# A change to a kernel

A Trainium2 kernel in raw Bass. Each change is traced through the code before it is run; then its result is given, and at the end why.

## The inputs

From the reference program:

~~~python
kernel_name = 'mk_prb_d1_jaxref_r8_fd708a'
_drawn_inputs = setup_inputs
def setup_inputs(seed: int=0):
    np.random.seed(seed)
    _w = jnp.asarray
    def _L0_attn_setup():
        import jax, jax.numpy as jnp
        import numpy as np
        N_HEADS = 16
        LOCAL_WINDOW = 64
        ROPE_BASE = 10000.0
        def _rotate_half(x):
            x1 = x[..., 0::2]
            x2 = x[..., 1::2]
            return jnp.stack((-x2, x1), axis=-1).reshape(x.shape)
        def _rope_cache(T, hd, dtype):
            half = hd // 2
            inv_freq = 1.0 / ROPE_BASE ** (jnp.arange(half, dtype=dtype) / half)
            t = jnp.arange(T, dtype=dtype)
            freqs = t[:, None] * inv_freq[None, :]
            cos = jnp.repeat(jnp.cos(freqs), 2, axis=-1)
            sin = jnp.repeat(jnp.sin(freqs), 2, axis=-1)
            return (cos, sin)
        key = jax.random.key(seed)
        k1, k2, k3, k4 = jax.random.split(key, 4)
        B, T, C = (2, 256, 128)
        x = jax.random.normal(k1, (B, T, C), dtype=jnp.float32)
        Wqkv = jax.random.normal(k2, (3 * C, C), dtype=jnp.float32) * 0.02
        Wproj = jax.random.normal(k3, (C, C), dtype=jnp.float32) * 0.02
        bproj = jax.random.normal(k4, (C,), dtype=jnp.float32) * 0.02
        return {'x': x, 'Wqkv': Wqkv, 'Wproj': Wproj, 'bproj': bproj}
    _L0_attn_in = _L0_attn_setup()
    def _L0_ffn_setup():
        import jax, jax.numpy as jnp
        import numpy as np
        NUM_EXPERTS = 8
        TOP_K = 2
        D = 128
        H = 4 * D
        B, S = (4, 256)
        key = jax.random.key(seed)
        ks = jax.random.split(key, 8)
        s = 0.02
        return {'x': jax.random.normal(ks[0], (B, S, D), dtype=jnp.float32), 'gate_w': jax.random.normal(ks[1], (NUM_EXPERTS, D), dtype=jnp.float32) * s, 'gate_b': jnp.zeros((NUM_EXPERTS,), dtype=jnp.float32), 'w1': jax.random.normal(ks[2], (NUM_EXPERTS, D, H), dtype=jnp.float32) * s, 'b1': jnp.zeros((NUM_EXPERTS, H), dtype=jnp.float32), 'w2': jax.random.normal(ks[3], (NUM_EXPERTS, H, D), dtype=jnp.float32) * s, 'b2': jnp.zeros((NUM_EXPERTS, D), dtype=jnp.float32)}
    _L0_ffn_in = _L0_ffn_setup()
    _d = {'L0_attn_x': _L0_attn_in['x'], 'L0_attn_Wqkv': _L0_attn_in['Wqkv'], 'L0_attn_Wproj': _L0_attn_in['Wproj'], 'L0_attn_bproj': _L0_attn_in['bproj'], 'L0_ffn_gate_w': _L0_ffn_in['gate_w'], 'L0_ffn_gate_b': _L0_ffn_in['gate_b'], 'L0_ffn_w1': _L0_ffn_in['w1'], 'L0_ffn_b1': _L0_ffn_in['b1'], 'L0_ffn_w2': _L0_ffn_in['w2'], 'L0_ffn_b2': _L0_ffn_in['b2']}
    _x0 = _d['L0_attn_x']
    _d['L0_attn_x'] = jax.random.normal(jax.random.fold_in(jax.random.key(seed), 1), (32, 256, 128), dtype=_x0.dtype)
    del _x0
    return _d
def setup_inputs(seed=0):
    import zlib
    import numpy as np
    out = dict(_drawn_inputs(seed))
    spreads = {'L0_ffn_gate_b': (0.0, 0.1), 'L0_ffn_b1': (0.0, 0.48), 'L0_ffn_b2': (0.0, 0.1)}
    factors = {'L0_attn_Wqkv': 6.39, 'L0_attn_Wproj': 6.27, 'L0_attn_bproj': 2.773}
    for name, (base, spread) in spreads.items():
        noise = np.random.default_rng([zlib.crc32(name.encode()), seed]).standard_normal(out[name].shape)
        drawn = base * np.exp(spread * noise) if base else spread * noise
        out[name] = jnp.asarray(drawn.astype(out[name].dtype))
    for name, factor in factors.items():
        out[name] = (out[name] * factor).astype(out[name].dtype)
    return out
~~~

## The kernel

This version passes the check below. Parts that the changes do not touch are left out, as marked.

~~~python
import concourse.bass as bass
from concourse import mybir
from contextlib import ExitStack
NT = 64
NP = 32
NU = 4 * NP
NE = 8
SL = 256
NS = 64 + 7
CUT = 16
NW = 4
NV = 2
NQ = 4
GR = (0, 4, 8, 16, 32, 48, 64)
NG = len(GR) - 1
NZ = NS * SL // 1024
AHEAD = 10
FIRST = -21
def schedule():
    order = [("stats", 0), ("norm", 0), ("turn", 0), ("stats", 1), ("norm", 1), ("turn", 1)]
    first = ((), (("less_mid", 15), ("proj", -9)), (), ())
    middle = ((("rope", 20), ("out", -4), ("yT", -8), ("mid", 16)), (("add", 19), ("lo", 15), ("mget", 3)),
# ... lines 23 to 25 left out
    def put(stages, q):
        order.extend((what, (q + d) // 4) for what, d in stages[q % 4] if 0 <= (q + d) // 4 < NP)
    ready, fetched = list(range(NT)), []
    for q in range(FIRST, NU + 11):
# ... lines 30 to 42 left out
        if 0 <= q < NU:
# ... lines 44 to 62 left out
        if 3 <= j < 3 + 10:
            order.extend([("clear", m) for m in (2 * j - 6, 2 * j - 5) if m <= NZ])
        r = j - (2 * (NG - 2) + 1)
        if 0 <= r < 8:
            order.append(("route", r))
        if r == 7:
            for u in range(NT):
                order.extend([("scatter", u, 0), ("scatter", u, 1)])
        if q > 4 * CUT:
            if len(fetched) > 2 and 4 * (fetched[0] // 2) + 11 <= q:
                order.append(("combine", fetched.pop(0)))
            while ready and len(fetched) < 4:
                fetched.append(ready[0])
                order.append(("gather", ready.pop(0)))
    while fetched or ready:
        order.append(("combine", fetched.pop(0)))
        if ready:
            fetched.append(ready[0])
            order.append(("gather", ready.pop(0)))
    return order
def attention_moe_kernel(nc, x, wqkv, wproj, bproj, gate_w, gate_b, w1, b1, w2, b2, cf, cb, out):
    f32 = mybir.dt.float32
    bf16 = mybir.dt.bfloat16
    i32 = mybir.dt.int32
    ALU = mybir.AluOpType
    ACT = mybir.ActivationFunctionType
    AX = mybir.AxisListType
    P = 128
    F = 512
    NEG = -3.0e38
    EPS = 1e-5
    SCALE = 8.0 ** -0.5
    ORDER = schedule()
    SC0, ST0 = 4 * CUT + 1 + AHEAD, 4 * CUT + 1
    Dst = [nc.dram_tensor(f"stack_{i}", (2, 6, P, 256), bf16).ap() for i in range(3)]
    Md = nc.dram_tensor("maxima", (2, 3 * 32, P), bf16).ap()
    Xs = nc.dram_tensor("slots_x", (NS * SL, P), f32).ap()
    Ys = nc.dram_tensor("slots_y", (NS * SL, P), f32).ap()
    ctx = ExitStack()
    with ctx:
        def sb(name, shape, dt=f32):
            return ctx.enter_context(nc.sbuf_tensor(name, shape, dt))
        xr = sb("xr", [P, NT, P])
        xn = sb("xn", [P, NT, P])
# ... lines 107 to 112 left out
        cf_s = sb("cf_s", [P, 128 + 1024 + 8 + NS])
        cb_s = sb("cb_s", [P, 7 * 128], bf16)
        identf = cf_s[:, 0:128]
# ... lines 116 to 119 left out
        identb = cb_s[:, 0:128]
# ... lines 121 to 125 left out
        onesb = cb_s[:, 768:896]
        bst = sb("bst", [P, 4, 6])
        mv = sb("mv", [P, NT, 2])
        nw = sb("nw", [P, 2, NT])
        nb = sb("nb", [P, NT])
        rs = sb("rs", [P, NT])
# ... lines 132 to 135 left out
        QK = sb("QK", [P, NQ, 2, 8 * 256], bf16)
        V = sb("V", [P, NV, 3, 8, 48])
# ... lines 138 to 141 left out
        PT = sb("PT", [P, 2, 1024])
# ... lines 143 to 146 left out
        wv_ = xn[:, 0:8 * NW, :].rearrange("p (n a b) c -> p n a (b c)", n=NW, a=2)
        w1b, w2b = wv_[:, :, 0, :], wv_[:, :, 1, :]
        b1b = sb("b1b", [P, NW, 4])
        b2b = xn[:, 32:32 + NW, :]
        tmp = sb("tmp", [P, 4, F])
        xs = xn[:, 36:44, :].rearrange("p (n a) c -> p n a c", a=2)
        xsT = xn[:, 44:50, :].rearrange("p (n a) c -> p n (a c)", a=2)
        hb = sb("hb", [P, 2, 4, SL])
        yb = xn[:, 50:54, :].rearrange("p (n a) c -> p n a c", a=2)
        G = sb("G", [P, NT * NE])
        t1, t2, tot, inc_ = (tmp[:, i, :] for i in range(4))
        zer = hb[:, 0, :, :].rearrange("p a b -> p (a b)")
        oh1 = hb[:, 1, 0:2, :].rearrange("p a b -> p (a b)")
        oh2 = hb[:, 1, 2:4, :].rearrange("p a b -> p (a b)")
        cb_f = hb[:, 1, :, :].rearrange("p a b -> p (a b)")[:, 0:896]
# ... lines 162 to 164 left out
        ix = sb("ix", [P, NT])
        pe_ = sb("pe_", [P, NT])
        pw = sb("pw", [P, 2, NT])
        pof = sb("pof", [P, 2, NT])
        pos = sb("pos", [P, 2, NT], i32)
        c8 = sb("c8", [P, 6, NE])
        ones8 = sb("ones8", [P, NT])
        te = sb("te", [P, 2, NS])
        tei = sb("tei", [P, NS], i32)
        g1 = xn[:, 54:62, :].rearrange("p (n a) c -> p n a c", a=2)
        o1 = sb("o1", [P, 2, P])
        o2 = sb("o2", [P, 2, P])
        ps = ctx.enter_context(nc.psum_tensor("ps", [P, 8, 512], f32))
        def semaphore(name):
            return ctx.enter_context(nc.semaphore(name))
        d_c, d_k, d_z = (semaphore(n) for n in ("d_c", "d_k", "d_z"))
        d_x = [semaphore(f"d_x{g}") for g in range(NG)]
        d_sc = [semaphore(f"d_sc{i}") for i in range(2)]
        d_w = [semaphore(f"d_w{i}") for i in range(3)]
        d_r = [semaphore(f"d_r{i}") for i in range(NQ)]
        d_m = [semaphore(f"d_m{i}") for i in range(2)]
        d_v = [semaphore(f"d_v{i}") for i in range(2)]
        d_e = [semaphore(f"d_e{i}") for i in range(4)]
        d_ew = [semaphore(f"d_ew{i}") for i in range(NW)]
        d_ey = [semaphore(f"d_ey{i}") for i in range(2)]
        d_g = [semaphore(f"d_g{i}") for i in range(4)]
        d_o = [semaphore(f"d_o{i}") for i in range(2)]
        e_xt, e_gate, e_rt, e_qk, e_v, e_split, e_sc, e_mt, e_st = (semaphore("e_" + n) for n in (
            "xt", "gate", "route", "qk", "values", "split", "scores", "maxT", "scoresT"))
        e_pv, e_ot, e_yt, e_pr, e_xs, e_up, e_dn = (semaphore("e_" + n) for n in (
            "pv", "outT", "yT", "proj", "slotT", "up", "down"))
        v_init, v_bst, v_stat, v_nrm, v_xn, v_gate, v_rt, v_rs = (semaphore("v_" + n) for n in (
            "init", "bnstats", "stat", "norm", "xn", "gate", "route", "slots"))
        v_rb, v_rc, v_mx, v_ms, v_rd, v_ys, v_att = (semaphore("v_" + n) for n in (
            "rope_b", "rope", "max", "msplit", "recip", "y", "attention"))
        v_xs, v_y, v_c1, v_c2 = (semaphore("v_" + n) for n in ("slotT", "expert", "comb1", "comb2"))
        a_xn, a_xt, a_px, a_v, a_split, a_mt = (semaphore("a_" + n) for n in (
            "xn", "xnT", "gate_exp", "v", "split", "maxT"))
        a_exp, a_os, a_yt, a_gel = (semaphore("a_" + n) for n in ("exp", "out", "yT", "gelu"))
        p_init, p_cb, p_nrm, p_b = (semaphore("p_" + n) for n in ("init", "const", "norm", "bias"))
        block = ctx.enter_context(nc.Block())
        LOADS_C = 5 * 16
        LOADS_K = 3 * 16
        ROUTED_POS, ROUTED_TE = 26, 34
        PNRM = 14
        xv = x.rearrange("(t p) c -> p t c", p=P)
        zv = Xs[0:NZ * 1024, :].rearrange("(n p j) c -> n p (j c)", p=P, j=8)
        def xn_ready(u):
            return (v_xn, u + 1) if u < 8 else (a_xn, u - 7)
        def v3(t):
            return t[:].rearrange("p (t e) -> p t e", e=NE)
        def b64(ap):
            return ap.unsqueeze(1).broadcast_to((P, NT, NE))
        def b8(ap):
            return ap.unsqueeze(2).broadcast_to((P, NT, NE))
        def qk_rows(i, g, n, s, hh, c0, w):
            return QK[64 * g:64 * g + n, s, i, hh * 256 + c0:hh * 256 + c0 + w]
        @block.sync
        def _(e):
            for g in range(NG):
                e.dma_start(xr[:, GR[g]:GR[g + 1], :], xv[:, GR[g]:GR[g + 1], :]).then_inc(d_x[g], 16)
            for what, *a in ORDER:
# ... lines 227 to 238 left out
                elif what == "load":
# ... lines 240 to 242 left out
                    e.wait_ge(p_init, 4)
                    if b >= NQ:
                        e.wait_ge(e_st, 4 * (b - NQ) + 4)
                    for i in range(2):
                        Dv = Dst[b % 3][i].rearrange("s (d h) t -> (s d) (h t)", h=16)
# ... lines 248 to 250 left out
                elif what == "clear":
                    n = a[0]
                    rows = min(1024, NS * SL - n * 1024)
                    o = zv[n] if n < NZ else Xs[NZ * 1024:NS * SL, :].rearrange("(p j) c -> p (j c)", p=P)
                    e.wait_ge(v_init, 1)
                    e.dma_start(o, zer[:, 0:rows]).then_inc(d_z, 16)
                elif what == "eload":
                    i = a[0]
                    if i == 0:
                        e.wait_ge(d_sc[0], 16 * NT)
                        e.wait_ge(d_sc[1], 16 * NT)
                    if i >= 4:
                        e.wait_ge(e_xs, i - 3)
                    e.dma_start(xs[:, i % 4, :, :], Xs[i * SL:(i + 1) * SL, :].rearrange(
                        "(s p) c -> p s c", p=P)).then_inc(d_e[i % 4], 16)
                elif what == "wload":
# ... lines 267 to 279 left out
                    if i >= NW:
                        e.wait_ge(a_gel, 4 * (i - NW) + 4)
                    e.dma_start(b1b[:, s, :], b1[bass.ds(v, 1), :].rearrange("a (p c) -> p (a c)", c=4)).then_inc(
                        d_ew[s], 16)
                    if i >= NW:
                        e.wait_ge(v_y, i - NW + 1)
                    e.dma_start(b2b[:, s, :], b2[bass.ds(v, 1), :].broadcast_to((P, P))).then_inc(d_ew[s], 16)
                elif what == "down":
                    i = a[0]
                    e.wait_ge(v_y, i + 1)
                    e.dma_start(Ys[i * SL:(i + 1) * SL, :].rearrange("(s p) c -> p s c", p=P),
                                yb[:, i % 2, :, :]).then_inc(d_ey[i % 2], 16)
                elif what == "combine":
                    u = a[0]
                    e.wait_ge(v_c2, u + 1)
                    e.dma_start(out[u * P:(u + 1) * P, :], o2[:, u % 2, :]).then_inc(d_o[u % 2], 16)
            e.wait_ge(d_o[0], 16 * NT // 2)
            e.wait_ge(d_o[1], 16 * NT // 2)
        @block.tensor
        def _(e):
            b4, b5, b6, b7 = [], [], [], []
            for what, *a in ORDER:
                if what == "turn":
                    for u0 in range(GR[a[0]], GR[a[0] + 1], 4):
                        q = u0 // 4
                        B = 4 if q % 2 else 7
# ... lines 306 to 308 left out
                        for j in range(4):
                            e.wait_ge(*xn_ready(u0 + j))
                            k = e.transpose(ps[:, B, j * P:(j + 1) * P], xn[:, u0 + j, :], identf)
                        k.then_inc(e_xt, 1)
# ... lines 313 to 354 left out
                elif what in ("less_hi", "less_mid"):
                    b = a[0]
                    m = 0 if what == "less_hi" else 1
                    e.wait_ge(a_split, 3 * b + m + 1)
# ... lines 359 to 401 left out
                elif what == "scoresT":
# ... lines 403 to 407 left out
                    else:
                        e.wait_ge(v_gate, NG)
                        e.wait_ge(v_rt, 18)
                    if a[0] == ST0:
                        e.wait_ge(a_gel, 4 * NS)
                    for blk in range(2) if t == 0 else (None,):
                        for g in range(2):
# ... lines 415 to 477 left out
                elif what == "etr":
# ... lines 479 to 482 left out
                    for j in range(2):
                        k = e.transpose(ps[:, 7, j * P:(j + 1) * P], xs[:, i % 4, j, :], identf)
# ... lines 485 to 501 left out
                elif what == "down":
# ... lines 503 to 514 left out
                    if s:
                        b5 = [(v_y, i + 1)]
                    else:
                        b4 = [(v_y, i + 1)]
        @block.vector
        def _(e):
            nrm = 0
            e.memset(zer[:], 0.0).then_inc(v_init, 1)
            for what, *a in ORDER:
# ... lines 524 to 534 left out
                elif what == "norm":
# ... lines 536 to 561 left out
                    for u in range(u0, u1):
                        e.tensor_scalar(xn[:, u, :], xr[:, u, :], mv[:, u, 0:1], rs[:, u:u + 1], ALU.subtract,
                                        ALU.mult).then_inc(v_xn, 1)
                elif what == "gates":
                    g = a[0]
# ... lines 567 to 572 left out
                elif what == "route":
                    part = a[0]
                    if part == 0:
                        e.wait_ge(v_gate, NG)
                        e.wait_ge(p_cb, 1)
                        e.tensor_scalar(c8[:, 5, :], iota8, -8.0, None, ALU.add).then_inc(v_rt, 1)
                        e.reduce_max(m1[:], v3(G), AX.X).then_inc(v_rt, 1)
                        e.wait_ge(v_rt, 2)
                        e.tensor_tensor(v3(t1), v3(G), b8(m1[:]), ALU.is_equal).then_inc(v_rt, 1)
                        e.wait_ge(v_rt, 3)
                        e.scalar_tensor_tensor(out=v3(t1), in0=v3(t1), scalar=-8.0, in1=b64(iota8), op0=ALU.mult,
                                               op1=ALU.add).then_inc(v_rt, 1)
                    elif part == 1:
                        e.wait_ge(v_rt, 4)
                        e.tensor_reduce(ix[:], v3(t1), AX.X, ALU.min).then_inc(v_rt, 1)
                        e.wait_ge(v_rt, 5)
                        e.tensor_tensor(v3(oh1), b64(c8[:, 5, :]), b8(ix[:]), ALU.is_equal).then_inc(v_rt, 1)
# ... lines 590 to 608 left out
                    elif part == 4:
# ... lines 610 to 615 left out
                        e.wait_ge(v_rt, 16)
                        e.tensor_tensor(pw[:, 1, :], pe_[:], pw[:, 0, :], ALU.mult).then_inc(v_rt, 1)
                        e.wait_ge(e_rt, 2)
                        e.tensor_copy(tot[:], ps[:, 3, :]).then_inc(v_rt, 1)
                        e.wait_ge(v_rt, 18)
                        e.wait_ge(p_init, 5)
# ... lines 622 to 714 left out
                elif what == "residual":
                    b = a[0]
                    e.wait_ge(e_pr, b + 1)
                    e.tensor_tensor(xr[:, 2 * b:2 * b + 2, :], ps[:, 7, 256:512].rearrange("p (t c) -> p t c", t=2),
                                    xr[:, 2 * b:2 * b + 2, :], ALU.add).then_inc(v_att, 1)
                elif what == "etr":
                    i = a[0]
                    e.wait_ge(e_xs, i + 1)
                    if i >= 3:
                        e.wait_ge(e_up, 2 * (i - 3) + 2)
                    e.tensor_copy(xsT[:, i % 3, :], ps[:, 7, 0:SL]).then_inc(v_xs, 1)
                elif what == "down":
                    i = a[0]
                    s = i % 2
                    e.wait_ge(e_dn, i + 1)
                    e.wait_ge(p_b, i + 1)
                    if i >= 2:
                        e.wait_ge(d_ey[s], 16 * (i // 2))
                    e.tensor_tensor(yb[:, s, :, :], ps[:, 4 + s, 0:SL].rearrange("p (j d) -> p j d", j=2),
                                    b2b[:, i % NW, :].unsqueeze(1).broadcast_to((P, 2, P)), ALU.add).then_inc(v_y, 1)
                elif what == "combine":
                    u = a[0]
                    s = u % 2
                    e.wait_ge(d_g[u % 4], 32 * (u // 4 + 1))
                    e.wait_ge(v_att, u // 2 + 1)
                    if u >= 2:
                        e.wait_ge(v_c2, u - 1)
                    e.scalar_tensor_tensor(out=o1[:, s, :], in0=g1[:, u % 4, 0, :], scalar=pw[:, 0, u:u + 1],
                                           in1=xr[:, u, :], op0=ALU.mult, op1=ALU.add).then_inc(v_c1, 1)
                    e.wait_ge(v_c1, u + 1)
                    if u >= 2:
                        e.wait_ge(d_o[s], 16 * (u // 2))
                    e.scalar_tensor_tensor(out=o2[:, s, :], in0=g1[:, u % 4, 1, :], scalar=pw[:, 1, u:u + 1],
                                           in1=o1[:, s, :], op0=ALU.mult, op1=ALU.add).then_inc(v_c2, 1)
        @block.scalar
        def _(e):
# ... lines 751 to 757 left out
            for what, *a in ORDER:
                if what == "apply":
                    g = a[0]
                    e.wait_ge(p_nrm, PNRM * (g - 1))
                    for u in range(GR[g], GR[g + 1]):
                        e.activation(xn[:, u, :], xr[:, u, :], ACT.Identity, bias=nb[:, u:u + 1],
                                     scale=rs[:, u:u + 1]).then_inc(a_xn, 1)
                elif what == "turn":
                    for u0 in range(GR[a[0]], GR[a[0] + 1], 4):
# ... lines 767 to 839 left out
        def _(e):
            e.memset(V[:].rearrange("p a w n s -> p (a w n s)"), 0.0).then_inc(p_init, 1)
            e.wait_ge(p_init, 1)
            e.memset(V[:].rearrange("p a w n (c s) -> p (a w n) c s", s=16)[:, :, 0:3:2, 8:9], 1.0).then_inc(p_init, 1)
            e.wait_ge(p_init, 2)
            e.memset(QK[32:64, :, 1, :], 1.0).then_inc(p_init, 1)
            e.wait_ge(p_init, 3)
            e.memset(QK[96:128, :, 1, :], 1.0).then_inc(p_init, 1)
            e.wait_ge(p_init, 4)
            e.memset(ones8[:], 1.0).then_inc(p_init, 1)
            e.wait_ge(p_init, 5)
            e.wait_ge(d_k, LOADS_K)
            e.tensor_copy(cb_s[:], cb_f).then_inc(p_cb, 1)
            for what, *a in ORDER:
                if what == "norm" and a[0] >= 2:
# ... lines 855 to 870 left out
                    e.tensor_tensor(n1, n2, b_, ALU.mult).then_inc(p_nrm, 1)
                    e.wait_ge(p_nrm, k + 1)
                    e.tensor_scalar(n1, n1, -1.0, 0.0, ALU.mult, ALU.add).then_inc(p_nrm, 1)
                elif what == "scatter":
                    u, n = a
                    if u == 0:
                        e.wait_ge(v_rt, ROUTED_POS)
                        e.wait_ge(d_z, 16 * (NZ + 1))
                        e.wait_ge(v_xn, 8)
                    if u >= 8:
                        e.wait_ge(a_xn, u - 7)
                    e.indirect_dma_start(out=Xs, out_offset=bass.IndirectOffsetOnAxis(ap=pos[:, n, u:u + 1], axis=0),
                                         in_=xn[:, u, :], in_offset=None).then_inc(d_sc[n], 16)
                elif what == "wload":
                    i = a[0]
                    s = i % NW
                    e.wait_ge(d_ew[s], 64 * (i // NW + 1))
                    e.wait_ge(d_k, LOADS_K)
                    e.tensor_tensor(b2b[:, s, :], b2b[:, s, :], bp_s[:], ALU.add).then_inc(p_b, 1)
                elif what == "gather":
                    u = a[0]
                    if u == 0:
                        e.wait_ge(d_ey[0], 16 * ((NS + 1) // 2))
                        e.wait_ge(d_ey[1], 16 * (NS // 2))
                    if u >= 4:
                        e.wait_ge(v_c2, u - 3)
                    for n in range(2):
                        e.indirect_dma_start(out=g1[:, u % 4, n, :], out_offset=None, in_=Ys,
                                             in_offset=bass.IndirectOffsetOnAxis(ap=pos[:, n, u:u + 1], axis=0)
                                             ).then_inc(d_g[u % 4], 16)
def _constants():
    import numpy as np
    half = 4
    inv = (1.0 / np.float32(10000.0) ** (np.arange(half, dtype=np.float32) / np.float32(half))).astype(np.float32)
    fr = (np.arange(256, dtype=np.float32)[:, None] * inv[None, :]).astype(np.float32)
    cos, sin = np.cos(fr).astype(np.float32), np.sin(fr).astype(np.float32)
    d = np.arange(8)
    sign = np.where(d % 2 == 0, -1.0, 1.0).astype(np.float32)
    C = np.repeat(cos[:, d // 2], 16, axis=1)
    S = np.repeat(sin[:, d // 2] * sign, 16, axis=1)
    C = np.concatenate([C, C], 1).reshape(2, 128, 256).transpose(1, 0, 2).reshape(128, 512)
    S = np.concatenate([S, S], 1).reshape(2, 128, 256).transpose(1, 0, 2).reshape(128, 512)
    one = np.ones((128, 1), np.float32)
    cf = np.concatenate([np.eye(128, dtype=np.float32), C, S, one * np.arange(8, dtype=np.float32),
                         one * (256.0 * np.arange(71, dtype=np.float32))], 1)
    bad = -3.0e38
    r = np.arange(128)
    row, col = r[:, None] % 64, r[None, :] % 64
    behind = np.where(col < row, bad, 0.0)
    ahead = np.where(col > row, bad, 0.0)
    own = r[None, :] < 64
    win = np.where(own, behind, ahead)
    win0 = np.where(own, ahead, bad)
    up = (r[:, None] < r[None, :]).astype(np.float32)
    cb = np.concatenate([np.eye(128), -np.eye(128), row == col, win, win0, up, np.ones((128, 128))], 1).astype(np.float32)
    return np.ascontiguousarray(cf.astype(np.float32)), np.ascontiguousarray(cb)
def kernel(**inputs):
# ... lines 928 to 942 left out
    args = [nc.dram_tensor(k, a.shape, _mybir.dt.from_np(a.dtype), kind="ExternalInput").ap()
            for k, a in arrays.items()]
    o = nc.dram_tensor("out_0", (8192, 128), _mybir.dt.float32, kind="ExternalOutput").ap()
# ... lines 946 to 949 left out
~~~

## The check

Each version is built for the chip and then run in the instruction-level simulator with its race detector on. The run must end, and the outputs must be finite and agree with the reference within bounds. A version can fail by a data race, a semaphore race, a deadlock, NaN or inf, wrong values, a read of memory that it has not written, or a refusal by the build. The simulator fills memory that was never written with NaN and refuses most reads of bytes that still belong to an earlier tile.

## Change 1, to the kernel above

~~~diff
--- before.py
+++ after.py
@@ -7,13 +7,15 @@
 NE = 8
 SL = 256
 NS = 64 + 7
-CUT = 16
+CUT = 27
 NW = 4
 NV = 2
 NQ = 4
-GR = (0, 4, 8, 16, 32, 48, 64)
+GR = (0, 4, 8, 16, 24, 32, 40, 48, 56, 64)
 NG = len(GR) - 1
-NZ = NS * SL // 1024
+W = 132
+NZ = 22
+NF = 16
 AHEAD = 10
 FIRST = -21
 def schedule():
@@ -25,7 +27,8 @@
             (("load", 13), ("qk", 21), ("turn_y", -7), ("less_hi", 17)))
     def put(stages, q):
         order.extend((what, (q + d) // 4) for what, d in stages[q % 4] if 0 <= (q + d) // 4 < NP)
-    ready, fetched = list(range(NT)), []
+    moved, done = 0, 0
+    routed = 2 * (NG - 2) + 1 + 8 + FIRST
     for q in range(FIRST, NU + 11):
         j = q - FIRST
         if q == 4 * CUT + 1:
@@ -40,6 +43,7 @@
                 if i + 1 < NS:
                     order.append(("up", i + 1))
                 order.append(("down", i))
+            order.extend([("fetch", b) for b in range(NF)])
         if 0 <= q < NU:
             order.append(("scoresT", q))
         put(first, q)
@@ -60,25 +64,24 @@
                 order.append(("gates", g - 1))
             else:
                 order.extend([("gates", 0), ("gates", 1)])
-        if 3 <= j < 3 + 10:
-            order.extend([("clear", m) for m in (2 * j - 6, 2 * j - 5) if m <= NZ])
-        r = j - (2 * (NG - 2) + 1)
+        if 0 <= j < 11:
+            order.extend([("clear", 2 * j), ("clear", 2 * j + 1)])
+        r = q - routed + 8
         if 0 <= r < 8:
             order.append(("route", r))
-        if r == 7:
-            for u in range(NT):
-                order.extend([("scatter", u, 0), ("scatter", u, 1)])
-        if q > 4 * CUT:
-            if len(fetched) > 2 and 4 * (fetched[0] // 2) + 11 <= q:
-                order.append(("combine", fetched.pop(0)))
-            while ready and len(fetched) < 4:
-                fetched.append(ready[0])
-                order.append(("gather", ready.pop(0)))
-    while fetched or ready:
-        order.append(("combine", fetched.pop(0)))
-        if ready:
-            fetched.append(ready[0])
-            order.append(("gather", ready.pop(0)))
+        while moved < 2 * NT and moved * (4 * CUT - routed) < 2 * NT * (q - routed):
+            order.append(("scatter", moved // 2, moved % 2, q + AHEAD))
+            moved += 1
+        if q > 4 * CUT + 2:
+            for k in range(done, min(NP, 2 * (q - 4 * CUT - 2))):
+                order.append(("combine", k))
+                done = k + 1
+                if k + NF < NP:
+                    order.append(("fetch", k + NF))
+                if (CUT + k) % NP < CUT:
+                    order.append(("store", (CUT + k) % NP))
+            if (q - 10) % 4 == 0 and CUT <= (q - 10) // 4 < NP:
+                order.append(("store", (q - 10) // 4))
     return order
 def attention_moe_kernel(nc, x, wqkv, wproj, bproj, gate_w, gate_b, w1, b1, w2, b2, cf, cb, out):
     f32 = mybir.dt.float32
@@ -96,27 +99,29 @@
     SC0, ST0 = 4 * CUT + 1 + AHEAD, 4 * CUT + 1
     Dst = [nc.dram_tensor(f"stack_{i}", (2, 6, P, 256), bf16).ap() for i in range(3)]
     Md = nc.dram_tensor("maxima", (2, 3 * 32, P), bf16).ap()
-    Xs = nc.dram_tensor("slots_x", (NS * SL, P), f32).ap()
-    Ys = nc.dram_tensor("slots_y", (NS * SL, P), f32).ap()
+    Xs = nc.dram_tensor("slots_x", (NS * SL, W), f32).ap()
+    Ys = nc.dram_tensor("chosen_y", (2 * (NT * 128 + 1), P), f32).ap()
     ctx = ExitStack()
     with ctx:
         def sb(name, shape, dt=f32):
             return ctx.enter_context(nc.sbuf_tensor(name, shape, dt))
         xr = sb("xr", [P, NT, P])
-        xn = sb("xn", [P, NT, P])
+        xflat = sb("xn", [P, NT * W])
+        xn = xflat[:].rearrange("p (t c) -> p t c", c=W)
         xnT = sb("xnT", [P, NT * P])
         wq_s = sb("wq_s", [P, 384])
         wp_s = sb("wp_s", [P, P])
         gw_s = sb("gw_s", [P, NE])
         bp_s = sb("bp_s", [P, P])
         gb_s = sb("gb_s", [P, NE])
-        cf_s = sb("cf_s", [P, 128 + 1024 + 8 + NS])
+        cf_s = sb("cf_s", [P, 128 + 1024 + 8 + NS + NT])
         cb_s = sb("cb_s", [P, 7 * 128], bf16)
         identf = cf_s[:, 0:128]
         cosT = cf_s[:, 128:640]
         sinT = cf_s[:, 640:1152]
         iota8 = cf_s[:, 1152:1160]
         starts = cf_s[:, 1160:1160 + NS]
+        first_row = cf_s[:, 1160 + NS:1160 + NS + NT]
         identb = cb_s[:, 0:128]
         minus = cb_s[:, 128:256]
         unit = cb_s[:, 256:384]
@@ -144,15 +149,16 @@
         rd = sb("rd", [P, 32])
         ys = sb("ys", [P, 256])
         yT = sb("yT", [P, 256])
-        wv_ = xn[:, 0:8 * NW, :].rearrange("p (n a b) c -> p n a (b c)", n=NW, a=2)
+        wv_ = xflat[:, 0:1024 * NW].rearrange("p (n a c) -> p n a c", n=NW, a=2)
         w1b, w2b = wv_[:, :, 0, :], wv_[:, :, 1, :]
         b1b = sb("b1b", [P, NW, 4])
-        b2b = xn[:, 32:32 + NW, :]
+        b2b = xflat[:, 4096:4608].rearrange("p (n c) -> p n c", n=NW)
         tmp = sb("tmp", [P, 4, F])
-        xs = xn[:, 36:44, :].rearrange("p (n a) c -> p n a c", a=2)
-        xsT = xn[:, 44:50, :].rearrange("p (n a) c -> p n (a c)", a=2)
+        xs = xflat[:, 4608:4608 + 8 * W].rearrange("p (n a c) -> p n a c", n=4, a=2)
+        xsT = xflat[:, 5664:6432].rearrange("p (n c) -> p n c", n=3)
         hb = sb("hb", [P, 2, 4, SL])
-        yb = xn[:, 50:54, :].rearrange("p (n a) c -> p n a c", a=2)
+        yb = xflat[:, 6432:7456].rearrange("p (n a c) -> p n a c", n=4, a=2)
+        gy = xflat[:, 0:NF * 512].rearrange("p (n t a c) -> p n t a c", n=NF, t=2, a=2)
         G = sb("G", [P, NT * NE])
         t1, t2, tot, inc_ = (tmp[:, i, :] for i in range(4))
         zer = hb[:, 0, :, :].rearrange("p a b -> p (a b)")
@@ -171,9 +177,9 @@
         ones8 = sb("ones8", [P, NT])
         te = sb("te", [P, 2, NS])
         tei = sb("tei", [P, NS], i32)
-        g1 = xn[:, 54:62, :].rearrange("p (n a) c -> p n a c", a=2)
-        o1 = sb("o1", [P, 2, P])
-        o2 = sb("o2", [P, 2, P])
+        to = sb("to", [P, 4, 2], i32)
+        eq = sb("eq", [P, 2, 2])
+        wt = sb("wt", [P, 4, 2])
         ps = ctx.enter_context(nc.psum_tensor("ps", [P, 8, 512], f32))
         def semaphore(name):
             return ctx.enter_context(nc.semaphore(name))
@@ -186,9 +192,9 @@
         d_v = [semaphore(f"d_v{i}") for i in range(2)]
         d_e = [semaphore(f"d_e{i}") for i in range(4)]
         d_ew = [semaphore(f"d_ew{i}") for i in range(NW)]
-        d_ey = [semaphore(f"d_ey{i}") for i in range(2)]
-        d_g = [semaphore(f"d_g{i}") for i in range(4)]
-        d_o = [semaphore(f"d_o{i}") for i in range(2)]
+        d_ey = [semaphore(f"d_ey{i}") for i in range(4)]
+        d_g = [semaphore(f"d_g{i}") for i in range(NF)]
+        d_o, d_one = semaphore("d_o"), semaphore("d_one")
         e_xt, e_gate, e_rt, e_qk, e_v, e_split, e_sc, e_mt, e_st = (semaphore("e_" + n) for n in (
             "xt", "gate", "route", "qk", "values", "split", "scores", "maxT", "scoresT"))
         e_pv, e_ot, e_yt, e_pr, e_xs, e_up, e_dn = (semaphore("e_" + n) for n in (
@@ -197,20 +203,27 @@
             "init", "bnstats", "stat", "norm", "xn", "gate", "route", "slots"))
         v_rb, v_rc, v_mx, v_ms, v_rd, v_ys, v_att = (semaphore("v_" + n) for n in (
             "rope_b", "rope", "max", "msplit", "recip", "y", "attention"))
-        v_xs, v_y, v_c1, v_c2 = (semaphore("v_" + n) for n in ("slotT", "expert", "comb1", "comb2"))
+        v_xs, v_to, v_wt, v_y, v_row, v_cmb = (semaphore("v_" + n) for n in (
+            "slotT", "slot_row", "slot_weight", "expert", "row", "combine"))
         a_xn, a_xt, a_px, a_v, a_split, a_mt = (semaphore("a_" + n) for n in (
             "xn", "xnT", "gate_exp", "v", "split", "maxT"))
         a_exp, a_os, a_yt, a_gel = (semaphore("a_" + n) for n in ("exp", "out", "yT", "gelu"))
-        p_init, p_cb, p_nrm, p_b = (semaphore("p_" + n) for n in ("init", "const", "norm", "bias"))
+        p_init, p_cb, p_nrm, p_xn, p_b, p_cmb = (semaphore("p_" + n) for n in (
+            "init", "const", "norm", "xn", "bias", "combine"))
         block = ctx.enter_context(nc.Block())
         LOADS_C = 5 * 16
         LOADS_K = 3 * 16
         ROUTED_POS, ROUTED_TE = 26, 34
         PNRM = 14
         xv = x.rearrange("(t p) c -> p t c", p=P)
-        zv = Xs[0:NZ * 1024, :].rearrange("(n p j) c -> n p (j c)", p=P, j=8)
+        zv = Xs.rearrange("(p j) c -> p (j c)", p=P).rearrange("p (n f) -> n p f", n=NZ)
+        ZF = NS * SL // P * W // NZ
+        yv = Ys[2:, :].rearrange("(t p a) c -> p t a c", p=P, a=2)
+        ov_ = out.rearrange("(t p) c -> p t c", p=P)
         def xn_ready(u):
-            return (v_xn, u + 1) if u < 8 else (a_xn, u - 7)
+            if u < 8:
+                return v_xn, u + 1
+            return (p_xn, 4 * (u // 8 - 1) + u % 8 + 1) if u % 8 < 4 else (a_xn, 4 * (u // 8 - 1) + u % 8 - 3)
         def v3(t):
             return t[:].rearrange("p (t e) -> p t e", e=NE)
         def b64(ap):
@@ -240,7 +253,6 @@
                     b = a[0]
                     s = b % NQ
                     e.wait_ge(d_w[b % 3], 96 * (b // 3 + 1))
-                    e.wait_ge(p_init, 4)
                     if b >= NQ:
                         e.wait_ge(e_st, 4 * (b - NQ) + 4)
                     for i in range(2):
@@ -249,11 +261,8 @@
                             e.dma_start(QK[64 * g:64 * g + 48, s, i, :],
                                         Dv[:, g * 2048:(g + 1) * 2048]).then_inc(d_r[s], 16)
                 elif what == "clear":
-                    n = a[0]
-                    rows = min(1024, NS * SL - n * 1024)
-                    o = zv[n] if n < NZ else Xs[NZ * 1024:NS * SL, :].rearrange("(p j) c -> p (j c)", p=P)
                     e.wait_ge(v_init, 1)
-                    e.dma_start(o, zer[:, 0:rows]).then_inc(d_z, 16)
+                    e.dma_start(zv[a[0]], zer[:, 0:ZF]).then_inc(d_z, 16)
                 elif what == "eload":
                     i = a[0]
                     if i == 0:
@@ -261,6 +270,7 @@
                         e.wait_ge(d_sc[1], 16 * NT)
                     if i >= 4:
                         e.wait_ge(e_xs, i - 3)
+                        e.wait_ge(v_wt, i - 3)
                     e.dma_start(xs[:, i % 4, :, :], Xs[i * SL:(i + 1) * SL, :].rearrange(
                         "(s p) c -> p s c", p=P)).then_inc(d_e[i % 4], 16)
                 elif what == "wload":
@@ -282,19 +292,23 @@
                     e.dma_start(b1b[:, s, :], b1[bass.ds(v, 1), :].rearrange("a (p c) -> p (a c)", c=4)).then_inc(
                         d_ew[s], 16)
                     if i >= NW:
-                        e.wait_ge(v_y, i - NW + 1)
+                        e.wait_ge(v_y, 3 * (i - NW) + 1)
                     e.dma_start(b2b[:, s, :], b2[bass.ds(v, 1), :].broadcast_to((P, P))).then_inc(d_ew[s], 16)
-                elif what == "down":
-                    i = a[0]
-                    e.wait_ge(v_y, i + 1)
-                    e.dma_start(Ys[i * SL:(i + 1) * SL, :].rearrange("(s p) c -> p s c", p=P),
-                                yb[:, i % 2, :, :]).then_inc(d_ey[i % 2], 16)
-                elif what == "combine":
-                    u = a[0]
-                    e.wait_ge(v_c2, u + 1)
-                    e.dma_start(out[u * P:(u + 1) * P, :], o2[:, u % 2, :]).then_inc(d_o[u % 2], 16)
-            e.wait_ge(d_o[0], 16 * NT // 2)
-            e.wait_ge(d_o[1], 16 * NT // 2)
+                elif what == "fetch":
+                    k = a[0]
+                    b = (CUT + k) % NP
+                    if k == 0:
+                        for i in range(4):
+                            e.wait_ge(d_ey[i], 32 * ((NS - i + 3) // 4))
+                    if k >= NF:
+                        e.wait_ge(v_cmb, k - NF + 1)
+                    e.dma_start(gy[:, k % NF, :, :, :], yv[:, 2 * b:2 * b + 2, :, :]).then_inc(d_g[k % NF], 16)
+                elif what == "store":
+                    b = a[0]
+                    e.wait_ge(v_cmb, (b - CUT) % NP + 1)
+                    e.wait_ge(v_att, b + 1)
+                    e.dma_start(ov_[:, 2 * b:2 * b + 2, :], xr[:, 2 * b:2 * b + 2, :]).then_inc(d_o, 16)
+            e.wait_ge(d_o, 16 * NP)
         @block.tensor
         def _(e):
             b4, b5, b6, b7 = [], [], [], []
@@ -308,7 +322,7 @@
                             e.wait_ge(sem, v)
                         for j in range(4):
                             e.wait_ge(*xn_ready(u0 + j))
-                            k = e.transpose(ps[:, B, j * P:(j + 1) * P], xn[:, u0 + j, :], identf)
+                            k = e.transpose(ps[:, B, j * P:(j + 1) * P], xn[:, u0 + j, 0:P], identf)
                         k.then_inc(e_xt, 1)
                         if B == 4:
                             b4 = [(a_xt, q + 1)]
@@ -355,6 +369,7 @@
                 elif what in ("less_hi", "less_mid"):
                     b = a[0]
                     m = 0 if what == "less_hi" else 1
+                    e.wait_ge(p_cb, 1)
                     e.wait_ge(a_split, 3 * b + m + 1)
                     e.matmul(ps[:, 6, :].rearrange("p (a t) -> p a t", a=2), minus, sp[:, b % 2, :, m, :], start=False,
                              stop=m == 1, skip_group_check=True).then_inc(e_split, 1)
@@ -408,6 +423,7 @@
                     else:
                         e.wait_ge(v_gate, NG)
                         e.wait_ge(v_rt, 18)
+                        e.wait_ge(d_one, 32 * NQ)
                     if a[0] == ST0:
                         e.wait_ge(a_gel, 4 * NS)
                     for blk in range(2) if t == 0 else (None,):
@@ -481,7 +497,7 @@
                         e.wait_ge(sem, v)
                     e.wait_ge(d_e[i % 4], 16 * (i // 4 + 1))
                     for j in range(2):
-                        k = e.transpose(ps[:, 7, j * P:(j + 1) * P], xs[:, i % 4, j, :], identf)
+                        k = e.transpose(ps[:, 7, j * P:(j + 1) * P], xs[:, i % 4, j, 0:P], identf)
                     k.then_inc(e_xs, 1)
                     b7 = [(v_xs, i + 1)]
                 elif what == "up":
@@ -513,9 +529,9 @@
                                          skip_group_check=True)
                     k.then_inc(e_dn, 1)
                     if s:
-                        b5 = [(v_y, i + 1)]
+                        b5 = [(v_y, 3 * i + 1)]
                     else:
-                        b4 = [(v_y, i + 1)]
+                        b4 = [(v_y, 3 * i + 1)]
         @block.vector
         def _(e):
             nrm = 0
@@ -560,7 +576,7 @@
                         nrm += 4
                     e.wait_ge(v_nrm, nrm)
                     for u in range(u0, u1):
-                        e.tensor_scalar(xn[:, u, :], xr[:, u, :], mv[:, u, 0:1], rs[:, u:u + 1], ALU.subtract,
+                        e.tensor_scalar(xn[:, u, 0:P], xr[:, u, :], mv[:, u, 0:1], rs[:, u:u + 1], ALU.subtract,
                                         ALU.mult).then_inc(v_xn, 1)
                 elif what == "gates":
                     g = a[0]
@@ -575,6 +591,7 @@
                     if part == 0:
                         e.wait_ge(v_gate, NG)
                         e.wait_ge(p_cb, 1)
+                        e.tensor_copy(xn[:, :, P], first_row).then_inc(v_row, 1)
                         e.tensor_scalar(c8[:, 5, :], iota8, -8.0, None, ALU.add).then_inc(v_rt, 1)
                         e.reduce_max(m1[:], v3(G), AX.X).then_inc(v_rt, 1)
                         e.wait_ge(v_rt, 2)
@@ -586,6 +603,7 @@
                         e.wait_ge(v_rt, 4)
                         e.tensor_reduce(ix[:], v3(t1), AX.X, ALU.min).then_inc(v_rt, 1)
                         e.wait_ge(v_rt, 5)
+                        e.tensor_scalar(xn[:, :, P + 1], ix[:], 8.0, None, ALU.add).then_inc(v_row, 1)
                         e.tensor_tensor(v3(oh1), b64(c8[:, 5, :]), b8(ix[:]), ALU.is_equal).then_inc(v_rt, 1)
                         e.wait_ge(v_rt, 6)
                         e.scalar_tensor_tensor(out=v3(t2), in0=v3(oh1), scalar=NEG, in1=v3(G), op0=ALU.mult,
@@ -615,10 +633,13 @@
                         e.reciprocal(pw[:, 0, :], m1[:]).then_inc(v_rt, 1)
                         e.wait_ge(v_rt, 16)
                         e.tensor_tensor(pw[:, 1, :], pe_[:], pw[:, 0, :], ALU.mult).then_inc(v_rt, 1)
+                        e.wait_ge(v_rt, 17)
+                        e.tensor_copy(xn[:, :, P + 3], pw[:, 1, :]).then_inc(v_row, 1)
+                        e.tensor_tensor(xn[:, :, P + 2], pw[:, 0, :], pw[:, 1, :], ALU.subtract).then_inc(v_row, 1)
                         e.wait_ge(e_rt, 2)
                         e.tensor_copy(tot[:], ps[:, 3, :]).then_inc(v_rt, 1)
                         e.wait_ge(v_rt, 18)
-                        e.wait_ge(p_init, 5)
+                        e.wait_ge(p_init, 3)
                         for ex in range(NE):
                             k = e.tensor_tensor_scan(v3(inc_)[:, :, ex], ones8[:], v3(tot)[:, :, ex], 0.0, ALU.mult,
                                                      ALU.add)
@@ -715,6 +736,8 @@
                 elif what == "residual":
                     b = a[0]
                     e.wait_ge(e_pr, b + 1)
+                    if b >= CUT:
+                        e.wait_ge(v_cmb, b - CUT + 1)
                     e.tensor_tensor(xr[:, 2 * b:2 * b + 2, :], ps[:, 7, 256:512].rearrange("p (t c) -> p t c", t=2),
                                     xr[:, 2 * b:2 * b + 2, :], ALU.add).then_inc(v_att, 1)
                 elif what == "etr":
@@ -723,29 +746,37 @@
                     if i >= 3:
                         e.wait_ge(e_up, 2 * (i - 3) + 2)
                     e.tensor_copy(xsT[:, i % 3, :], ps[:, 7, 0:SL]).then_inc(v_xs, 1)
+                    if i >= 4:
+                        e.wait_ge(d_ey[i % 4], 32 * (i // 4))
+                    first, r = eq[:, i % 2, :], xs[:, i % 4, :, :]
+                    e.tensor_scalar(first, r[:, :, P + 1], te[:, (NE - 2) % 2, i:i + 1], None,
+                                    ALU.is_equal).then_inc(v_to, 1)
+                    e.wait_ge(v_to, 3 * i + 1)
+                    e.tensor_tensor(to[:, i % 4, :], first, r[:, :, P], ALU.add).then_inc(v_to, 1)
+                    e.tensor_tensor(first, first, r[:, :, P + 2], ALU.mult).then_inc(v_to, 1)
+                    e.wait_ge(v_to, 3 * i + 3)
+                    e.tensor_tensor(wt[:, i % 4, :], first, r[:, :, P + 3], ALU.add).then_inc(v_wt, 1)
                 elif what == "down":
                     i = a[0]
                     s = i % 2
                     e.wait_ge(e_dn, i + 1)
                     e.wait_ge(p_b, i + 1)
-                    if i >= 2:
-                        e.wait_ge(d_ey[s], 16 * (i // 2))
-                    e.tensor_tensor(yb[:, s, :, :], ps[:, 4 + s, 0:SL].rearrange("p (j d) -> p j d", j=2),
+                    if i >= 4:
+                        e.wait_ge(d_ey[i % 4], 32 * (i // 4))
+                    e.tensor_tensor(yb[:, i % 4, :, :], ps[:, 4 + s, 0:SL].rearrange("p (j d) -> p j d", j=2),
                                     b2b[:, i % NW, :].unsqueeze(1).broadcast_to((P, 2, P)), ALU.add).then_inc(v_y, 1)
+                    e.wait_ge(v_y, 3 * i + 1)
+                    e.wait_ge(v_wt, i + 1)
+                    for j in range(2):
+                        e.tensor_scalar(yb[:, i % 4, j, :], yb[:, i % 4, j, :], wt[:, i % 4, j:j + 1], None,
+                                        ALU.mult).then_inc(v_y, 1)
                 elif what == "combine":
-                    u = a[0]
-                    s = u % 2
-                    e.wait_ge(d_g[u % 4], 32 * (u // 4 + 1))
-                    e.wait_ge(v_att, u // 2 + 1)
-                    if u >= 2:
-                        e.wait_ge(v_c2, u - 1)
-                    e.scalar_tensor_tensor(out=o1[:, s, :], in0=g1[:, u % 4, 0, :], scalar=pw[:, 0, u:u + 1],
-                                           in1=xr[:, u, :], op0=ALU.mult, op1=ALU.add).then_inc(v_c1, 1)
-                    e.wait_ge(v_c1, u + 1)
-                    if u >= 2:
-                        e.wait_ge(d_o[s], 16 * (u // 2))
-                    e.scalar_tensor_tensor(out=o2[:, s, :], in0=g1[:, u % 4, 1, :], scalar=pw[:, 1, u:u + 1],
-                                           in1=o1[:, s, :], op0=ALU.mult, op1=ALU.add).then_inc(v_c2, 1)
+                    b = (CUT + a[0]) % NP
+                    e.wait_ge(p_cmb, a[0] + 1)
+                    if b < CUT:
+                        e.wait_ge(v_att, b + 1)
+                    e.tensor_tensor(xr[:, 2 * b:2 * b + 2, :], xr[:, 2 * b:2 * b + 2, :], gy[:, a[0] % NF, :, 0, :],
+                                    ALU.add).then_inc(v_cmb, 1)
         @block.scalar
         def _(e):
             for o, i in ((cf_s[:, 0:128], cf[:, 0:128]), (gw_s[:], gate_w), (wq_s[:], wqkv),
@@ -755,12 +786,17 @@
                 e.dma_start(o, i).then_inc(d_k, 16)
             e.wait_ge(v_init, 1)
             e.activation(PT[:, 0, 0:8], zer[:, 0:8], ACT.Exp)
+            e.wait_ge(p_cb, 1)
+            for n in range(NQ):
+                for g in range(2):
+                    e.dma_start(QK[64 * g + 48:64 * g + 51, n, 1, :].rearrange("p (r c) -> p r c", c=P),
+                                onesb[0:3, :].unsqueeze(1).broadcast_to((3, 16, P))).then_inc(d_one, 16)
             for what, *a in ORDER:
                 if what == "apply":
                     g = a[0]
                     e.wait_ge(p_nrm, PNRM * (g - 1))
-                    for u in range(GR[g], GR[g + 1]):
-                        e.activation(xn[:, u, :], xr[:, u, :], ACT.Identity, bias=nb[:, u:u + 1],
+                    for u in range(GR[g] + 4, GR[g + 1]):
+                        e.activation(xn[:, u, 0:P], xr[:, u, :], ACT.Identity, bias=nb[:, u:u + 1],
                                      scale=rs[:, u:u + 1]).then_inc(a_xn, 1)
                 elif what == "turn":
                     for u0 in range(GR[a[0]], GR[a[0] + 1], 4):
@@ -838,18 +874,13 @@
                                      bias=b1b[:, i % NW, c:c + 1]).then_inc(a_gel, 1)
         @block.gpsimd
         def _(e):
+            e.wait_ge(d_k, LOADS_K)
+            e.tensor_copy(cb_s[:], cb_f).then_inc(p_cb, 1)
             e.memset(V[:].rearrange("p a w n s -> p (a w n s)"), 0.0).then_inc(p_init, 1)
             e.wait_ge(p_init, 1)
             e.memset(V[:].rearrange("p a w n (c s) -> p (a w n) c s", s=16)[:, :, 0:3:2, 8:9], 1.0).then_inc(p_init, 1)
             e.wait_ge(p_init, 2)
-            e.memset(QK[32:64, :, 1, :], 1.0).then_inc(p_init, 1)
-            e.wait_ge(p_init, 3)
-            e.memset(QK[96:128, :, 1, :], 1.0).then_inc(p_init, 1)
-            e.wait_ge(p_init, 4)
             e.memset(ones8[:], 1.0).then_inc(p_init, 1)
-            e.wait_ge(p_init, 5)
-            e.wait_ge(d_k, LOADS_K)
-            e.tensor_copy(cb_s[:], cb_f).then_inc(p_cb, 1)
             for what, *a in ORDER:
                 if what == "norm" and a[0] >= 2:
                     g = a[0]
@@ -871,33 +902,41 @@
                     e.tensor_tensor(n1, n2, b_, ALU.mult).then_inc(p_nrm, 1)
                     e.wait_ge(p_nrm, k + 1)
                     e.tensor_scalar(n1, n1, -1.0, 0.0, ALU.mult, ALU.add).then_inc(p_nrm, 1)
+                elif what == "apply":
+                    g = a[0]
+                    e.wait_ge(p_nrm, PNRM * (g - 1))
+                    for u in range(GR[g], GR[g] + 4):
+                        e.tensor_scalar(xn[:, u, 0:P], xr[:, u, :], mv[:, u, 0:1], rs[:, u:u + 1], ALU.subtract,
+                                        ALU.mult).then_inc(p_xn, 1)
                 elif what == "scatter":
-                    u, n = a
+                    u, n, unit_ = a
                     if u == 0:
                         e.wait_ge(v_rt, ROUTED_POS)
-                        e.wait_ge(d_z, 16 * (NZ + 1))
+                        e.wait_ge(v_row, 4)
+                        e.wait_ge(d_z, 16 * NZ)
                         e.wait_ge(v_xn, 8)
-                    if u >= 8:
-                        e.wait_ge(a_xn, u - 7)
+                        e.wait_ge(a_xn, 4 * (NG - 2))
+                        e.wait_ge(p_xn, 4 * (NG - 2))
+                    if n == 0 or u % 2:
+                        e.wait_ge(v_mx, min(unit_, NU))
                     e.indirect_dma_start(out=Xs, out_offset=bass.IndirectOffsetOnAxis(ap=pos[:, n, u:u + 1], axis=0),
                                          in_=xn[:, u, :], in_offset=None).then_inc(d_sc[n], 16)
+                elif what == "down":
+                    i = a[0]
+                    e.wait_ge(v_y, 3 * i + 3)
+                    for j in range(2):
+                        e.indirect_dma_start(out=Ys, out_offset=bass.IndirectOffsetOnAxis(ap=to[:, i % 4, j:j + 1], axis=0),
+                                             in_=yb[:, i % 4, j, :], in_offset=None).then_inc(d_ey[i % 4], 16)
+                elif what == "combine":
+                    n = a[0] % NF
+                    e.wait_ge(d_g[n], 16 * (a[0] // NF + 1))
+                    e.tensor_tensor(gy[:, n, :, 0, :], gy[:, n, :, 0, :], gy[:, n, :, 1, :], ALU.add).then_inc(p_cmb, 1)
                 elif what == "wload":
                     i = a[0]
                     s = i % NW
                     e.wait_ge(d_ew[s], 64 * (i // NW + 1))
                     e.wait_ge(d_k, LOADS_K)
                     e.tensor_tensor(b2b[:, s, :], b2b[:, s, :], bp_s[:], ALU.add).then_inc(p_b, 1)
-                elif what == "gather":
-                    u = a[0]
-                    if u == 0:
-                        e.wait_ge(d_ey[0], 16 * ((NS + 1) // 2))
-                        e.wait_ge(d_ey[1], 16 * (NS // 2))
-                    if u >= 4:
-                        e.wait_ge(v_c2, u - 3)
-                    for n in range(2):
-                        e.indirect_dma_start(out=g1[:, u % 4, n, :], out_offset=None, in_=Ys,
-                                             in_offset=bass.IndirectOffsetOnAxis(ap=pos[:, n, u:u + 1], axis=0)
-                                             ).then_inc(d_g[u % 4], 16)
 def _constants():
     import numpy as np
     half = 4
@@ -912,7 +951,8 @@
     S = np.concatenate([S, S], 1).reshape(2, 128, 256).transpose(1, 0, 2).reshape(128, 512)
     one = np.ones((128, 1), np.float32)
     cf = np.concatenate([np.eye(128, dtype=np.float32), C, S, one * np.arange(8, dtype=np.float32),
-                         one * (256.0 * np.arange(71, dtype=np.float32))], 1)
+                         one * (256.0 * np.arange(71, dtype=np.float32)),
+                         2.0 * (np.arange(64)[None, :] * 128 + np.arange(128)[:, None] + 1)], 1)
     bad = -3.0e38
     r = np.arange(128)
     row, col = r[:, None] % 64, r[None, :] % 64
~~~

### Trace

1. Hunks in order.
   - `CUT` 16 to 27, `GR` to 9 groups, `W=132`, `NZ=22`, `NF=16`.
   - `schedule`: spread scatters, `fetch`, `combine` per block, `store`.
   - `Xs` rows widen to 132; `Ys` becomes `chosen_y`, 16386 rows.
   - `xn` becomes a view of `xflat`; weights, `xs`, `xsT`, `yb`, `gy` are carved from it.
   - `to`, `eq`, `wt` are new; `g1`, `o1`, `o2` go.
   - `d_ey` has 4 semaphores, `d_g` 16; `d_one`, `v_to`, `v_wt`, `v_row`, `v_cmb`, `p_xn`, `p_cmb` are new.
   - QK ones come by DMA; `p_init` ends at 3.
   - GpSimd shares `apply`, scatters results, and adds pairs; `cf` gains 64 columns.

2. Clears. ZF = 142 * 132 / 22 = 852, inside the 1024 columns of `zer`. j = 0..10 issues 2j and 2j+1, so 22 clears, and scatter u=0 waits `d_z, 16 * NZ` = 352. All of `Xs` is zero before the first scatter.

3. Groups. `xn_ready`: u=8 gives p_xn 1, u=12 gives a_xn 1, u=63 gives a_xn 4*6+7-3 = 28. GpSimd writes 4 tiles in each of 7 groups, ScalarE the other 4, and the scatter waits 4*(NG-2) = 28 on both. SBUF operands only, so GpSimd is legal here. The group loops left out cannot be traced.

4. Route columns. P is written from `first_row` at part 0, P+1 is `ix + 8`, and P+3 and P+2 follow `wait_ge(v_rt, 17)`. Four `v_row` increments match `wait_ge(v_row, 4)`. `ix` is the minimum over expert-8, so P+1 holds the first expert. The loads of `cf_s` beyond column 128 are left out. Transposes read only 0:P, so these writes hit other bytes.

5. Scatter schedule. routed = 2*7+1+8-21 = 2, so the route parts are at q = -6..1 and scatters start at q = 3. At q = 108, `moved*106 < 128*106` brings moved to 128, before the expert block at q = 109. The wait is `v_mx >= q+10`, at most 118, while SC0 = 119. Could it hang GpSimd? The increments of `v_mx` are left out; `min(unit_, NU)` fits one per unit, and no printed attention line waits on a scatter before `eload` 0.

6. QK ones. Rows 48:51 in each half, 4 slots, 2 halves, 16 each: 128, which equals `32 * NQ` in `scoresT`. The source `onesb` follows `wait_ge(p_cb, 1)`, and that copy waits only `d_k`, issued earlier on ScalarE. Source [3,16,128] and destination [3,16,128] agree. Are rows 51 to 63, formerly memset, read? Only half i=1 was memset, and `load` prints 48 rows, so a read past 51 would have met unwritten rows on side 0. The maxima load is left out. `load` itself writes rows 0..47, disjoint from the ones, so losing `p_init, 4` removes nothing it needs.

7. `p_init`: three increments remain, and the scan waits 3 for `ones8`. V memsets keep values 1 and 2.

8. Expert `etr`. VectorE reads `xs` after `e_xs`, which follows `d_e`. `to = first + row`, with row 2T+2, so first choice lands at 2T+3 and second at 2T+2; `yv` starts at row 2, so every token's pair is found. `wt = first*(w0-w1)+w1` is right for both. `te[:, (NE-2) % 2]` is buffer 0; its producers are left out, and seven compares would end there.

9. Reuse in `etr`. `eq[i%2]` is rewritten at i+2 with no wait in `etr` that names the `v_wt` read of i; between them stand the `v_to` waits of tile i+1. Both are on VectorE; the Trainium skill's VectorE page says the next op does not start until the pipeline empties, and that a same-engine read-after-write is the case still unsafe. This is a write after a read. The reads after writes here have `v_to` waits: 3i+1 before the add, 3i+3 before `wt`. `to` and `wt` wait `d_ey[i%4] >= 32*(i//4)`, which covers tile i-4. `eload` i waits `v_wt, i-3`, covering the last reads of its `xs` slot.

10. `down`. First add increments `v_y` to 3i+1, then the two scales reach 3i+3; GpSimd waits that before scattering. PE and `wload` use 3i+1, enough for PSUM and `b2b`. Counts on `d_ey`: (74, 73, 72, 71)//4 = 18, 18, 18, 17, sum 71. Each wait takes both DMAs in full, so the shared semaphore is never read at a partial value.

11. Deadlock through `d_ey`? `etr` i needs GpSimd `down` i-4, which needs VectorE `down` i-4. `etr` already waits `e_up` of i-3; the exact lookahead is partly left out, yet three `xsT` buffers imply less than four. No printed cycle.

12. Dummy rows. Padding slots carry zeros, so `to` is 0, or 1 where the tile's expert is 0; several rows of one DMA, and DMAs of different tiles, write rows 0 and 1 with no order. Is that a race? The weight there is 0*0+0, so every writer stores zero, and nothing reads rows 0 and 1, since `yv` is `Ys[2:, :]`. The DMA page says one duplicate lands. It can matter only to a detector that resolves indirect rows; the passing kernel's unordered scatters into all of `Xs` show it does not charge whole tensors. This remains the open risk.

13. Combine. `gy` takes columns 0..8191 of 8448, after all `d_ey`; those imply the PE reads, `b2b`, `xs` and `yb` uses ended. Fetch k+16 waits `v_cmb, k+1`; GpSimd's add precedes VectorE's by `p_cmb`. Combine 0..4 (blocks 27..31) stand at q = 111..113, and the store of 27 is at 118, consistent with a residual after combine. For blocks 0..26 combine waits `v_att, b+1`; block 26 is k=31 at q=126. Stores: 27 plus 5 (q = 118..134, below 139) is 32, equal to `d_o, 16 * NP`.

14. Space: +1024 and +256 bytes and 80 for the small tiles, less 2048 for `o1`, `o2`: a net drop.

15. Weighing: counts, slots and values close. The riskiest new access is the result scatter's repeated dummy rows; `yv = Ys[2:, :]` keeps them unread, though two unordered writes might still be reported. The forecast is a pass, with a data race as the chief alternative.

Verdict before the run: it passes the check (chance of passing: 66 in 100).

### Result

The version failed with a data race.

~~~text
RaceCondition: Single-core race (core 0)
WRITE(chosen_y) without proper synchronization with prior op WRITE(chosen_y) that updates d_ey3 to 208, but this WRITE only waited on d_ey3 >= 192. Both are SDMA packets (numbered per (queue, engine) ring, over the whole run, in the order their producers registered them): prior is packets on SWDGE queue 0 (qPoolDynamic) engines 13,14,15 (#182 on engine 0); current is packets on SWDGE queue 0 (qPoolDynamic) engines 0,1,2,3,4,5,6,7,8,9,10,11,12,13,14,15 (#183 on engine 0): the two DMAs spray these bytes over their engines differently (or the simulator does not know which engine moves which byte  [cut]
Prior Instruction I-18124 :  PL DMACopy out=[dt.float32@chosen_y_set:[[128, 16386], [1, 128]]] in=[dt.float32@xn_set+7200:[[8448, 128], [1, 128]], dt.int32@to_set+6:[[8, 128], [1, 1]], R[Pool_last_index_18122]] queue=qPoolDynamic mode=Copy oob_is_err=True cce_op=AluOpType.bypass single_packet=False ant_dge_precooked=False  update:S[d_ey3]+=16
Current Instruction I-18127 :  PL DMACopy out=[dt.float32@chosen_y_set:[[128, 16386], [1, 128]]] in=[dt.float32@xn_set+7328:[[8448, 128], [1, 128]], dt.int32@to_set+7:[[8, 128], [1, 1]], R[Pool_last_index_18125]] queue=qPoolDynamic mode=Copy oob_is_err=True cce_op=AluOpType.bypass single_packet=False ant_dge_precooked=False  update:S[d_ey3]+=16
~~~

## Trying a fix

Step 12: `to_set+6` and `to_set+7` feed both halves of one tile, likely 27, and padding in each names row 0 or 1. The second waited only 192; the first raises `d_ey3` to 208. Padding needs distinct rows over partitions, halves and four buffers. The message is cut.

~~~diff
--- before.py
+++ after.py
@@ -101,5 +101,5 @@
     Md = nc.dram_tensor("maxima", (2, 3 * 32, P), bf16).ap()
     Xs = nc.dram_tensor("slots_x", (NS * SL, W), f32).ap()
-    Ys = nc.dram_tensor("chosen_y", (2 * (NT * 128 + 1), P), f32).ap()
+    Ys = nc.dram_tensor("chosen_y", (2 * (NT * 128 + 1) + 2048, P), f32).ap()
     ctx = ExitStack()
     with ctx:
@@ -179,5 +179,5 @@
         tei = sb("tei", [P, NS], i32)
         to = sb("to", [P, 4, 2], i32)
-        eq = sb("eq", [P, 2, 2])
+        eq = sb("eq", [P, 4, 2])
         wt = sb("wt", [P, 4, 2])
         ps = ctx.enter_context(nc.psum_tensor("ps", [P, 8, 512], f32))
@@ -219,5 +219,5 @@
         zv = Xs.rearrange("(p j) c -> p (j c)", p=P).rearrange("p (n f) -> n p f", n=NZ)
         ZF = NS * SL // P * W // NZ
-        yv = Ys[2:, :].rearrange("(t p a) c -> p t a c", p=P, a=2)
+        yv = Ys[2050:, :].rearrange("(t p a) c -> p t a c", p=P, a=2)
         ov_ = out.rearrange("(t p) c -> p t c", p=P)
         def xn_ready(u):
@@ -592,5 +592,5 @@
                         e.wait_ge(v_gate, NG)
                         e.wait_ge(p_cb, 1)
-                        e.tensor_copy(xn[:, :, P], first_row).then_inc(v_row, 1)
+                        e.tensor_scalar(xn[:, :, P], first_row, 2048.0, None, ALU.add).then_inc(v_row, 1)
                         e.tensor_scalar(c8[:, 5, :], iota8, -8.0, None, ALU.add).then_inc(v_rt, 1)
                         e.reduce_max(m1[:], v3(G), AX.X).then_inc(v_rt, 1)
@@ -752,8 +752,11 @@
                     e.tensor_scalar(first, r[:, :, P + 1], te[:, (NE - 2) % 2, i:i + 1], None,
                                     ALU.is_equal).then_inc(v_to, 1)
-                    e.wait_ge(v_to, 3 * i + 1)
-                    e.tensor_tensor(to[:, i % 4, :], first, r[:, :, P], ALU.add).then_inc(v_to, 1)
+                    dest = eq[:, 2 + i % 2, :]
+                    e.tensor_tensor(dest, r[:, :, P], first_row[:, 2 * (i % 4):2 * (i % 4) + 2],
+                                    ALU.max).then_inc(v_to, 1)
+                    e.wait_ge(v_to, 4 * i + 2)
+                    e.tensor_tensor(to[:, i % 4, :], first, dest, ALU.add).then_inc(v_to, 1)
                     e.tensor_tensor(first, first, r[:, :, P + 2], ALU.mult).then_inc(v_to, 1)
-                    e.wait_ge(v_to, 3 * i + 3)
+                    e.wait_ge(v_to, 4 * i + 4)
                     e.tensor_tensor(wt[:, i % 4, :], first, r[:, :, P + 3], ALU.add).then_inc(v_wt, 1)
                 elif what == "down":
~~~

Real rows become 2050 to 18433 and padding takes 2 to 2049, one pair per partition, half and buffer, so `max` picks the right one. Tile i+4 already waits for both scatters of tile i through `d_ey`. `v_to` rises to four per tile with both waits moved, and SBUF grows by 16 bytes. The risks are a left-out user of `v_to` and another race behind this one, such as in `combine` or the stores; a pass is likelier. Chance of passing: 80 in 100.

The patched version passed the check.

The pass confirms that padding with its own rows ends the report. The patch cures the fault for the check and adds no wait between the two scatters: they may still be in flight together, but they name different rows. It costs 2048 rows of `chosen_y` and one `ALU.max` per tile. The patched version was not run on a chip, and no run tested rows spaced by half and buffer alone, so no run shows that the report also called for a row of its own in each partition. The risk of a left-out user of `v_to` was none: `v_to` is new in change 1, and the parts left out are those that the changes do not touch. The reuse of `eq` at tile i+2, now with `dest` beside it, still has no wait of its own in `etr`; it rests on the `v_to` waits there of tiles i and i+1.

## Why change 1 failed

The deciding rule comes from the DMA page: DMAs on one queue are not ordered in their writes, and sharing the queue is not a substitute for a wait on the completion semaphore. Before the change each tile's results went out by one plain DMA to its own rows of `Ys`, so no two writes met. By the code a chip is not harmed: every padding writer stores zero weight times a finite value, and `yv = Ys[2:, :]` never reads those rows.

On a chip. Only the checker objects to this; by the code and the pages no harm to the result on a chip follows (not run).

The trace in hindsight. Step 12 found the colliding rows and left them as an open risk, on this ground: "It can matter only to a detector that resolves indirect rows; the passing kernel's unordered scatters into all of `Xs` show it does not charge whole tensors." That evidence does not clear equal rows. The `Xs` scatters pass unordered with distinct destination rows, so a checker that accepts them may resolve rows, and then equal rows in `to` collide. The forecast gave weight to equal values and the lack of a reader, whereas the check fails a race by access, not by value. Step 12 did not single out the nearest pair: the `for j in range(2)` loop of `down`, with no wait between its two DMAs.

Step 15 named a data race as the chief alternative, yet forecast a pass partly because `yv` leaves the rows unread, which has no bearing on a race between two writes.

Step 9 overreads the Vector page, which adds that a next op that is not held starts earlier, so the drain is no proof that the rewrite of `eq` is ordered. The patched version adds no wait there and passed, so the check did not object. The `v_to` waits of tile i+1 stand between the two tiles; whether the `v_wt` wait of `down` does too rests on schedule lines that are left out.

To carry over. When a change scatters padded slots by computed row, check whether two DMAs with no wait between them can name the same row. Equal values and rows that nobody reads protect the result, not the race check.
